# A change to a kernel

A Trainium2 kernel in Tile. Each change is traced through the code before it is run; then its result is given, and at the end why.

## The inputs

From the reference program:

~~~python
kernel_name = 'mk_conv_seq_d4_conv_nchw512_2cd87b'
~~~

The reference program's inputs, by name, type and shape:

~~~text
x: float32 [4, 512, 32, 32]
L0_conv_Wp: float32 [1536, 512]
L0_conv_bp: float32 [1536]
L0_conv_Wo: float32 [512, 512]
L0_conv_bo: float32 [512]
L1_conv_wq: float32 [64, 512]
L1_conv_bq: float32 [64]
L1_conv_wk: float32 [64, 512]
L1_conv_bk: float32 [64]
L1_conv_wv: float32 [512, 512]
L1_conv_bv: float32 [512]
L1_conv_gamma: float32 [1]
L2_conv_norm_w: float32 [512]
L2_conv_w_qkv: float32 [1536, 512]
L2_conv_b_qkv: float32 [1536]
L2_conv_w_proj: float32 [512, 512]
L2_conv_b_proj: float32 [512]
L3_conv_norm_w: float32 [512]
L3_conv_norm_b: float32 [512]
L3_conv_qkv_w: float32 [1536, 512]
L3_conv_qkv_b: float32 [1536]
L3_conv_proj_w: float32 [512, 512]
L3_conv_proj_b: float32 [512]
~~~

## The kernel

This version passes the check below.

~~~python
from contextlib import ExitStack
import numpy as np
import concourse.bacc as bacc
import concourse.bass as bass
import concourse.tile as tile
from concourse import mybir
from concourse._compat import with_exitstack
from concourse.bass_utils import run_bass_kernel_spmd
from concourse.masks import make_identity
F32 = mybir.dt.float32
AF = mybir.ActivationFunctionType
ALU = mybir.AluOpType
AX = mybir.AxisListType
P = 128
B = 4
C = 512
S = 1024
NC = C // P
NT = S // P
TB = 512
NTB = S // TB
QT = TB // P
M = 64
GROUP = 16
COLS = [
    ("bqkv0", 12),
    ("bo0", 4),
    ("nw2", 4),
    ("bqkv2", 12),
    ("bo2", 4),
    ("nw3", 4),
    ("nb3", 4),
    ("bqkv3", 12),
    ("bo3", 4),
]
COL = {}
for _name, _n in COLS:
    COL[_name] = sum(n for _, n in COLS[: len(COL)])
NCOLS = sum(n for _, n in COLS)
@with_exitstack
def conv_seq(ctx: ExitStack, tc: tile.TileContext, d: dict, out: bass.AP):
    nc = tc.nc
    const = ctx.enter_context(tc.tile_pool(name="const", bufs=1))
    xpool = ctx.enter_context(tc.tile_pool(name="xpool", bufs=1))
    wpool = ctx.enter_context(tc.tile_pool(name="wpool", bufs=1))
    work = ctx.enter_context(tc.tile_pool(name="work", bufs=1))
    small = ctx.enter_context(tc.tile_pool(name="small", bufs=4))
    PSUM = bass.MemoryType.PSUM
    ps_acc = ctx.enter_context(tc.tile_pool(name="ps_acc", bufs=2, space=PSUM))
    ps_sc = ctx.enter_context(tc.tile_pool(name="ps_sc", bufs=2, space=PSUM))
    ps_tr = ctx.enter_context(tc.tile_pool(name="ps_tr", bufs=2, space=PSUM))
    def acc_tile():
        return ps_acc.tile([P, TB], F32, tag="acc", name="acc")
    def load_wqkv(src, split=False):
        t = wpool.tile([P, NC, 3 * C], F32, tag="wqkv", name="wqkv")
        v = src.rearrange("(c p) o -> p c o", p=P)
        if split:
            return t, v
        nc.sync.dma_start(t, v)
        return t
    def load_wo(src):
        t = wpool.tile([P, NC, C], F32, tag="wo", name="wo")
        nc.sync.dma_start(t, src.rearrange("(c p) o -> p c o", p=P))
        return t
    xs = [xpool.tile([P, NC, S], F32, tag=f"x{b}", name=f"x{b}") for b in range(B)]
    xin = d["x"].rearrange("b (c p) s -> b p c s", p=P)
    xout = out.rearrange("b (c p) s -> b p c s", p=P)
    cols = const.tile([P, NCOLS], F32, name="cols")
    nc.sync.dma_start(cols, d["cols"])
    wqkv, wview = load_wqkv(d["wqkv0"], split=True)
    for c in range(NC):
        nc.sync.dma_start(xs[0][:, c, :], xin[0, :, c, :])
        nc.sync.dma_start(wqkv[:, c, :], wview[:, c, :])
    wo = load_wo(d["wo0"])
    for b in range(1, B):
        nc.sync.dma_start(xs[b], xin[b])
    wqk1 = work.tile([P, NC, 2 * M], F32, tag="xn", bufs=2, name="wqk1")
    nc.sync.dma_start(wqk1, d["wqk1"].rearrange("(c p) o -> p c o", p=P))
    wv1 = work.tile([P, NC, C], F32, tag="xn", bufs=2, name="wv1")
    nc.sync.dma_start(wv1, d["wv1"].rearrange("(c p) o -> p c o", p=P))
    bq1 = const.tile([M, 1], F32, name="bq1")
    nc.sync.dma_start(bq1, d["bq1"])
    bk1 = const.tile([P, M], F32, name="bk1")
    nc.sync.dma_start(bk1, d["bk1"].partition_broadcast(P))
    gamma = const.tile([P, 1], F32, name="gamma")
    nc.sync.dma_start(gamma, d["gamma"].partition_broadcast(P))
    ident = const.tile([P, P], F32, name="ident")
    make_identity(nc, ident)
    ones = const.tile([P, P], F32, name="ones")
    nc.vector.memset(ones, 1.0)
    eps = const.tile([P, 1], F32, name="eps")
    nc.vector.memset(eps, 1e-5)
    gmat = const.tile([P, P // GROUP, GROUP], F32, name="gmat")
    nc.vector.memset(gmat, 1.0 / GROUP)
    nc.gpsimd.affine_select(
        out=gmat, in_=gmat, pattern=[[-GROUP, P // GROUP], [0, GROUP]],
        compare_op=ALU.is_ge, fill=0.0, base=0, channel_multiplier=1,
    )
    nc.gpsimd.affine_select(
        out=gmat, in_=gmat, pattern=[[GROUP, P // GROUP], [0, GROUP]],
        compare_op=ALU.is_ge, fill=0.0, base=GROUP - 1, channel_multiplier=-1,
    )
    def col(name, c, p0=0, p1=P):
        return cols[p0:p1, COL[name] + c : COL[name] + c + 1]
    def project_qkv(wqkv, bias, scale, src):
        q = work.tile([P, NC, S], F32, tag="q", name="q")
        k = work.tile([P, NC, S], F32, tag="k", name="k")
        v = work.tile([P, NT, C], F32, tag="v", name="v")
        for tb in range(NTB):
            xb = src(tb)
            for o in range(2 * NC):
                ps = acc_tile()
                for c in range(NC):
                    nc.tensor.matmul(
                        ps, lhsT=wqkv[:, c, bass.ts(o, P)], rhs=xb[:, c, :],
                        start=(c == 0), stop=(c == NC - 1),
                    )
                if o < NC:
                    nc.vector.tensor_scalar(
                        q[:, o, bass.ts(tb, TB)], ps, col(bias, o), scale, ALU.add, ALU.mult
                    )
                else:
                    nc.scalar.activation(
                        k[:, o - NC, bass.ts(tb, TB)], ps, AF.Identity, bias=col(bias, o)
                    )
            for t in range(QT):
                ps = acc_tile()
                for c in range(NC):
                    nc.tensor.matmul(
                        ps, lhsT=xb[:, c, bass.ts(t, P)], rhs=wqkv[:, c, 2 * C : 3 * C],
                        start=(c == 0), stop=(c == NC - 1),
                    )
                if t % 2:
                    nc.scalar.copy(v[:, tb * QT + t, :], ps)
                else:
                    nc.vector.tensor_copy(v[:, tb * QT + t, :], ps)
        return q, k, v
    def attention(b, q, k, v, heads, bias, wo, bo, hooks, last):
        hd = C // heads
        nk = max(1, hd // P)
        x = xs[b]
        items = [(qb, h, t) for qb in range(NTB) for h in range(heads) for t in range(QT)]
        probs, pts, ots = {}, {}, {}
        def head_rows(h):
            if hd >= P:
                return [h * nk + i for i in range(nk)], 0, P
            per = P // hd
            return [h // per], (h % per) * hd, (h % per + 1) * hd
        def scores(i):
            qb, h, t = items[i]
            chunks, p0, p1 = head_rows(h)
            ps = ps_sc.tile([P, S], F32, tag="sc", name="sc")
            for half in range(NTB):
                for n, c in enumerate(chunks):
                    nc.tensor.matmul(
                        ps[:, bass.ts(half, TB)],
                        lhsT=q[p0:p1, c, bass.ts(qb * QT + t, P)],
                        rhs=k[p0:p1, c, bass.ts(half, TB)],
                        start=(n == 0), stop=(n == len(chunks) - 1),
                    )
            nmax = small.tile([P, 1], F32, tag="nmax", name="nmax")
            nc.vector.tensor_reduce(nmax, ps, AX.X, ALU.max, negate=True)
            pr = work.tile([P, S], F32, tag="pr", bufs=2, name="pr")
            rs = small.tile([P, 1], F32, tag="rs", name="rs")
            nc.scalar.activation(pr, ps, AF.Exp, bias=nmax, accum_out=rs)
            ri = small.tile([P, 1], F32, tag="ri", name="ri")
            nc.vector.reciprocal(ri, rs)
            nc.vector.tensor_scalar(pr, pr, ri, None, ALU.mult)
            probs[i] = pr
        def transposes(i):
            qb, h, t = items[i]
            if t == 0:
                pts[qb, h] = [
                    work.tile([P, NT // 2, TB], F32, tag="pt", bufs=3, name="pt") for _ in range(2)
                ]
            pr = probs.pop(i)
            for half in range(2):
                ps = ps_tr.tile([P, NT // 2, P], F32, tag="tr", name="tr")
                for j in range(NT // 2):
                    nc.tensor.transpose(ps[:, j, :], pr[:, bass.ts(half * (NT // 2) + j, P)], ident)
                dst = pts[qb, h][half][:, :, bass.ts(t, P)]
                if half:
                    nc.scalar.copy(dst, ps)
                else:
                    nc.vector.tensor_copy(dst, ps)
        def values(qb, h):
            pt = pts.pop((qb, h))
            if h == 0:
                ots[qb] = work.tile([P, NC, TB], F32, tag="ot", name="ot")
            chunks, p0, p1 = head_rows(h)
            for c in chunks:
                ps = acc_tile()
                for j in range(NT):
                    nc.tensor.matmul(
                        ps[p0:p1, :],
                        lhsT=v[:, j, c * P + p0 : c * P + p1],
                        rhs=pt[j // (NT // 2)][:, j % (NT // 2), :],
                        start=(j == 0), stop=(j == NT - 1),
                    )
                nc.scalar.activation(
                    ots[qb][p0:p1, c, :], ps[p0:p1, :], AF.Identity,
                    bias=col(bias, 2 * NC + c, p0, p1),
                )
        def project_out(qb):
            ot = ots.pop(qb)
            for o in range(NC):
                ps = acc_tile()
                for c in range(NC):
                    nc.tensor.matmul(
                        ps, lhsT=wo[:, c, bass.ts(o, P)], rhs=ot[:, c, :],
                        start=(c == 0), stop=(c == NC - 1),
                    )
                xv = x[:, o, bass.ts(qb, TB)]
                nc.vector.scalar_tensor_tensor(xv, ps, col(bo, o), xv, ALU.add, ALU.add)
                if last:
                    nc.sync.dma_start(xout[b, :, o, bass.ts(qb, TB)], xv)
        n, due = len(items), {}
        i = 0
        while i < n + 2 or due:
            if i < n:
                scores(i)
            if 0 <= i - 2 < n:
                transposes(i - 2)
                qb, h, t = items[i - 2]
                if t == QT - 1:
                    due.setdefault(i + 1, []).append((values, (qb, h)))
                    if h == heads - 1:
                        due.setdefault(i + 2, []).append((project_out, (qb,)))
            for f, args in due.pop(i, []):
                f(*args)
            if i in hooks:
                hooks[i]()
            i += 1
    def attention_layer(wqkv, wo, bias, bo, heads, norm=None, after_qkv=None, last=False):
        scale = float(C // heads) ** -0.5
        steps = NTB * heads * QT
        ready = {}
        def normed(b, tb):
            ready[b, tb] = norm(b, tb)
        if norm is not None:
            for tb in range(NTB):
                normed(0, tb)
        for b in range(B):
            if norm is None:
                src = lambda tb: xs[b][:, :, bass.ts(tb, TB)]
            else:
                src = lambda tb: ready.pop((b, tb))
            q, k, v = project_qkv(wqkv, bias, scale, src)
            hooks = {}
            if norm is not None and b + 1 < B:
                for tb in range(NTB):
                    hooks[steps // 2 + tb * steps // 4] = lambda tb=tb: normed(b + 1, tb)
            if b == B - 1 and after_qkv is not None:
                after_qkv()
            attention(b, q, k, v, heads, bias, wo, bo, hooks, last)
    attention_layer(wqkv, wo, "bqkv0", "bo0", heads=8)
    wqkv = load_wqkv(d["wqkv2"])
    wo = load_wo(d["wo2"])
    bv1 = work.tile([P, C], F32, tag="pr", bufs=2, name="bv1")
    nc.sync.dma_start(bv1, d["bv1"].partition_broadcast(P))
    def softplus(z, e, u, l):
        nc.vector.scalar_tensor_tensor(e, z, -1.0, z, ALU.mult, ALU.min)
        nc.scalar.activation(e, e, AF.Exp)
        nc.vector.tensor_scalar(u, e, 1.0, None, ALU.add)
        nc.scalar.activation(l, u, AF.Ln)
        nc.vector.scalar_tensor_tensor(u, u, 1.0, e, ALU.subtract, ALU.subtract)
        nc.vector.tensor_tensor(l, l, u, ALU.subtract)
        nc.vector.scalar_tensor_tensor(z, z, 0.0, l, ALU.max, ALU.add)
    def linear_attention(b):
        x = xs[b]
        qbuf = work.tile([P, NC, S], F32, tag="q", name="qbuf")
        qf = qbuf[:M, 0, :]
        for tb in range(NTB):
            ps = acc_tile()
            for c in range(NC):
                nc.tensor.matmul(
                    ps[:M, :], lhsT=wqk1[:, c, 0:M], rhs=x[:, c, bass.ts(tb, TB)],
                    start=(c == 0), stop=(c == NC - 1),
                )
            nc.scalar.activation(qf[:, bass.ts(tb, TB)], ps[:M, :], AF.Identity, bias=bq1)
        softplus(qf, qbuf[:M, 1, :], qbuf[:M, 2, :], qbuf[:M, 3, :])
        kbuf = work.tile([P, 4, NT, M], F32, tag="k", name="kbuf")
        kf = kbuf[:, 0]
        ps = acc_tile()
        for t in range(NT):
            for c in range(NC):
                nc.tensor.matmul(
                    ps[:, bass.ts(t, M)], lhsT=x[:, c, bass.ts(t, P)], rhs=wqk1[:, c, M : 2 * M],
                    start=(c == 0), stop=(c == NC - 1),
                )
        for t in range(NT):
            nc.vector.tensor_tensor(kf[:, t, :], ps[:, bass.ts(t, M)], bk1, ALU.add)
        softplus(kf, kbuf[:, 1], kbuf[:, 2], kbuf[:, 3])
        v = work.tile([P, NT, C], F32, tag="v", name="v1")
        for t in range(NT):
            ps = acc_tile()
            for c in range(NC):
                nc.tensor.matmul(
                    ps, lhsT=x[:, c, bass.ts(t, P)], rhs=wv1[:, c, :],
                    start=(c == 0), stop=(c == NC - 1),
                )
            nc.vector.tensor_tensor(v[:, t, :], ps, bv1, ALU.add)
        gate = small.tile([P, NC], F32, tag="gate", name="gate")
        gsum = small.tile([P, NC], F32, tag="gsum", name="gsum")
        nc.vector.tensor_reduce(gate, x, AX.X, ALU.max)
        nc.vector.tensor_reduce(gsum, x, AX.X, ALU.add)
        nc.vector.scalar_tensor_tensor(gate, gsum, 1.0 / S, gate, ALU.mult, ALU.add)
        nc.vector.tensor_scalar(gate, gate, gamma, None, ALU.mult)
        kv = work.tile([M, C], F32, tag="pt", bufs=3, name="kv")
        ps = acc_tile()
        for t in range(NT):
            nc.tensor.matmul(
                ps[:M, :], lhsT=kf[:, t, :], rhs=v[:, t, :], start=(t == 0), stop=(t == NT - 1)
            )
        nc.scalar.copy(kv, ps[:M, :])
        ksum = small.tile([M, M], F32, tag="ksum", bufs=2, name="ksum")
        ps = acc_tile()
        for t in range(NT):
            nc.tensor.matmul(
                ps[:M, :M], lhsT=kf[:, t, :], rhs=ones[:, :M], start=(t == 0), stop=(t == NT - 1)
            )
        nc.vector.tensor_scalar(ksum, ps[:M, :M], 1e-6, None, ALU.add)
        for tb in range(NTB):
            qv = qf[:, bass.ts(tb, TB)]
            ps = acc_tile()
            nc.tensor.matmul(ps[:M, :], lhsT=ksum, rhs=qv, start=True, stop=True)
            rd = work.tile([M, TB], F32, tag="pt", bufs=3, name="rd")
            nc.vector.reciprocal(rd, ps[:M, :])
            nc.vector.tensor_tensor(qv, qv, rd, ALU.mult)
            for o in range(NC):
                ps = acc_tile()
                nc.tensor.matmul(ps, lhsT=kv[:, bass.ts(o, P)], rhs=qv, start=True, stop=True)
                xv = x[:, o, bass.ts(tb, TB)]
                nc.vector.scalar_tensor_tensor(
                    xv, ps, gate[:, o : o + 1], xv, ALU.mult, ALU.add
                )
    for b in range(B):
        linear_attention(b)
    def layer_norm(b, tb):
        x = xs[b][:, :, bass.ts(tb, TB)]
        xn = work.tile([P, NC, TB], F32, tag="xn", bufs=2, name="ln")
        mean = acc_tile()
        for c in range(NC):
            nc.tensor.matmul(mean, lhsT=ones, rhs=x[:, c, :], start=(c == 0), stop=(c == NC - 1))
        for c in range(NC):
            nc.vector.scalar_tensor_tensor(
                xn[:, c, :], mean, -1.0 / C, x[:, c, :], ALU.mult, ALU.add
            )
        var = acc_tile()
        for c in range(NC):
            sq = work.tile([P, TB], F32, tag="sq", bufs=2, name="sq")
            nc.scalar.activation(sq, xn[:, c, :], AF.Square)
            nc.tensor.matmul(var, lhsT=ones, rhs=sq, start=(c == 0), stop=(c == NC - 1))
        rstd = work.tile([P, TB], F32, tag="sq", bufs=2, name="rstd")
        nc.scalar.activation(rstd, var, AF.Sqrt, bias=eps, scale=1.0 / C)
        nc.vector.reciprocal(rstd, rstd)
        for c in range(NC):
            nc.vector.scalar_tensor_tensor(
                xn[:, c, :], xn[:, c, :], col("nw2", c), rstd, ALU.mult, ALU.mult
            )
        return xn
    wqkv3 = []
    attention_layer(
        wqkv, wo, "bqkv2", "bo2", heads=1, norm=layer_norm,
        after_qkv=lambda: wqkv3.append(load_wqkv(d["wqkv3"])),
    )
    affine = {}
    def group_norm(b, tb):
        x = xs[b]
        if tb == 0:
            stats = small.tile([P, NC, NTB, nc.vector.BN_STATS_DIM], F32, tag="st", bufs=1, name="st")
            mv = small.tile([P, NC, 2], F32, tag="mv", bufs=1, name="mv")
            for c in range(NC):
                for t in range(NTB):
                    nc.vector.bn_stats(stats[:, c, t, :], x[:, c, bass.ts(t, TB)])
                nc.vector.bn_aggr(mv[:, c, :], stats[:, c, :, :].rearrange("p t s -> p (t s)"))
            g = gmat.rearrange("p a b -> p (a b)")
            ps = acc_tile()
            nc.tensor.matmul(
                ps[:, : 2 * NC], lhsT=g, rhs=mv.rearrange("p c s -> p (c s)"), start=True, stop=True
            )
            gs = small.tile([P, NC, 2], F32, tag="gs", bufs=1, name="gs")
            nc.vector.tensor_copy(gs.rearrange("p c s -> p (c s)"), ps[:, : 2 * NC])
            gm, gv = gs[:, :, 0], gs[:, :, 1]
            dm = small.tile([P, NC], F32, tag="dm", bufs=1, name="dm")
            nc.vector.tensor_tensor(dm, mv[:, :, 0], gm, ALU.subtract)
            nc.vector.tensor_tensor(dm, dm, dm, ALU.mult)
            ps = acc_tile()
            nc.tensor.matmul(ps[:, :NC], lhsT=g, rhs=dm, start=True, stop=True)
            a = small.tile([P, NC], F32, tag="ga", bufs=2, name="ga")
            sh = small.tile([P, NC], F32, tag="gb", bufs=2, name="gb")
            nc.vector.tensor_tensor(a, ps[:, :NC], gv, ALU.add)
            nc.scalar.activation(a, a, AF.Sqrt, bias=eps)
            nc.vector.reciprocal(a, a)
            nc.vector.tensor_tensor(a, a, cols[:, COL["nw3"] : COL["nw3"] + NC], ALU.mult)
            nc.vector.tensor_tensor(sh, gm, a, ALU.mult)
            nc.vector.tensor_tensor(sh, cols[:, COL["nb3"] : COL["nb3"] + NC], sh, ALU.subtract)
            affine[b] = a, sh
        a, sh = affine[b]
        xn = work.tile([P, NC, TB], F32, tag="xn", bufs=2, name="gn")
        for c in range(NC):
            nc.vector.tensor_scalar(
                xn[:, c, :], x[:, c, bass.ts(tb, TB)], a[:, c : c + 1], sh[:, c : c + 1],
                ALU.mult, ALU.add,
            )
        return xn
    wo = load_wo(d["wo3"])
    attention_layer(wqkv3[0], wo, "bqkv3", "bo3", heads=4, norm=group_norm, last=True)
def kernel(**inputs):
    f = {n: np.asarray(a) for n, a in inputs.items()}
    t = lambda a: np.ascontiguousarray(a.T)
    by_part = lambda a: a.reshape(8, 3, 64, -1).transpose(1, 0, 2, 3).reshape(1536, -1)
    vectors = [
        by_part(f["L0_conv_bp"]).ravel(),
        f["L0_conv_bo"],
        f["L2_conv_norm_w"],
        f["L2_conv_b_qkv"],
        f["L2_conv_b_proj"],
        f["L3_conv_norm_w"],
        f["L3_conv_norm_b"],
        f["L3_conv_qkv_b"],
        f["L3_conv_proj_b"],
    ]
    arrays = {
        "x": np.ascontiguousarray(f["x"].reshape(B, C, S)),
        "cols": t(np.concatenate(vectors).reshape(NCOLS, P)),
        "wqkv0": t(by_part(f["L0_conv_Wp"])),
        "wo0": t(f["L0_conv_Wo"]),
        "wqk1": t(np.concatenate([f["L1_conv_wq"], f["L1_conv_wk"]])),
        "wv1": t(f["L1_conv_wv"]),
        "bq1": np.ascontiguousarray(f["L1_conv_bq"].reshape(M, 1)),
        "bk1": np.ascontiguousarray(f["L1_conv_bk"]),
        "bv1": np.ascontiguousarray(f["L1_conv_bv"]),
        "gamma": np.ascontiguousarray(f["L1_conv_gamma"]),
        "wqkv2": t(f["L2_conv_w_qkv"]),
        "wo2": t(f["L2_conv_w_proj"]),
        "wqkv3": t(f["L3_conv_qkv_w"]),
        "wo3": t(f["L3_conv_proj_w"]),
    }
    nc = bacc.Bacc("TRN2", target_bir_lowering=False, num_devices=1)
    d = {
        n: nc.dram_tensor(f"in_{n}", a.shape, mybir.dt.from_np(a.dtype), kind="ExternalInput").ap()
        for n, a in arrays.items()
    }
    out = nc.dram_tensor("out_0", (B, C, S), F32, kind="ExternalOutput").ap()
    with tile.TileContext(nc) as tc:
        conv_seq(tc, d, out)
    r = run_bass_kernel_spmd(nc, [{f"in_{n}": a for n, a in arrays.items()}], core_ids=[0])
    return np.asarray(r.results[0]["out_0"]).reshape(B, C, 32, 32)
~~~

## The check

Each version is built for the chip and then run in the instruction-level simulator with its race detector on. The run must end, and the outputs must be finite and agree with the reference within bounds. A version can fail by a data race, a semaphore race, a deadlock, NaN or inf, wrong values, a read of memory that it has not written, or a refusal by the build. The simulator fills memory that was never written with NaN and refuses most reads of bytes that still belong to an earlier tile. Tile gives a tile its slot at its first write; tiles of one tag take their slots in the order in which the code first writes them, while other ready work may be reordered; a deadlock over slots is found when the kernel is built.

## Change 1, to the kernel above

~~~diff
--- before.py
+++ after.py
@@ -22,6 +22,7 @@
 QT = TB // P
 M = 64
 GROUP = 16
+LIMIT = 1e18
 COLS = [
     ("bqkv0", 12),
     ("bo0", 4),
@@ -38,7 +39,7 @@
     COL[_name] = sum(n for _, n in COLS[: len(COL)])
 NCOLS = sum(n for _, n in COLS)
 @with_exitstack
-def conv_seq(ctx: ExitStack, tc: tile.TileContext, d: dict, out: bass.AP):
+def general_path(ctx: ExitStack, tc: tile.TileContext, d: dict, out: bass.AP):
     nc = tc.nc
     const = ctx.enter_context(tc.tile_pool(name="const", bufs=1))
     xpool = ctx.enter_context(tc.tile_pool(name="xpool", bufs=1))
@@ -406,6 +407,411 @@
         return xn
     wo = load_wo(d["wo3"])
     attention_layer(wqkv3[0], wo, "bqkv3", "bo3", heads=4, norm=group_norm, last=True)
+@with_exitstack
+def plain_path(ctx: ExitStack, tc: tile.TileContext, d: dict, out: bass.AP, count):
+    nc = tc.nc
+    const = ctx.enter_context(tc.tile_pool(name="const", bufs=1))
+    xpool = ctx.enter_context(tc.tile_pool(name="xpool", bufs=1))
+    wpool = ctx.enter_context(tc.tile_pool(name="wpool", bufs=1))
+    work = ctx.enter_context(tc.tile_pool(name="work", bufs=1))
+    small = ctx.enter_context(tc.tile_pool(name="small", bufs=4))
+    PSUM = bass.MemoryType.PSUM
+    ps_acc = ctx.enter_context(tc.tile_pool(name="ps_acc", bufs=4, space=PSUM))
+    ps_sc = ctx.enter_context(tc.tile_pool(name="ps_sc", bufs=2, space=PSUM))
+    def acc_tile():
+        return ps_acc.tile([P, TB], F32, tag="acc", name="acc")
+    def load_wqkv(src, split=False):
+        t = wpool.tile([P, NC, 3 * C], F32, tag="wqkv", name="wqkv")
+        v = src.rearrange("(c p) o -> p c o", p=P)
+        if split:
+            return t, v
+        nc.sync.dma_start(t, v)
+        return t
+    def load_wo(src):
+        t = wpool.tile([P, NC, C], F32, tag="wo", name="wo")
+        nc.sync.dma_start(t, src.rearrange("(c p) o -> p c o", p=P))
+        return t
+    def load_bv(src):
+        t = wpool.tile([P, C], F32, tag="bv", name="bv")
+        nc.sync.dma_start(t, src.partition_broadcast(P))
+        return t
+    xs = [xpool.tile([P, NC, S], F32, tag=f"x{b}", name=f"x{b}") for b in range(B)]
+    xin = d["x"].rearrange("b (c p) s -> b p c s", p=P)
+    xout = out.rearrange("b (c p) s -> b p c s", p=P)
+    cols = const.tile([P, NCOLS], F32, name="cols")
+    nc.sync.dma_start(cols, d["cols"])
+    wqkv, wview = load_wqkv(d["wqkv0"], split=True)
+    for c in range(NC):
+        nc.sync.dma_start(xs[0][:, c, :], xin[0, :, c, :])
+        nc.sync.dma_start(wqkv[:, c, :], wview[:, c, :])
+    bv = load_bv(d["bv0"])
+    wo = load_wo(d["wo0"])
+    for b in range(1, B):
+        nc.sync.dma_start(xs[b], xin[b])
+    wqk1 = work.tile([P, NC, 2 * M], F32, tag="xn", bufs=2, name="wqk1")
+    nc.sync.dma_start(wqk1, d["wqk1"].rearrange("(c p) o -> p c o", p=P))
+    wv1 = work.tile([P, NC, C], F32, tag="xn", bufs=2, name="wv1")
+    nc.sync.dma_start(wv1, d["wv1"].rearrange("(c p) o -> p c o", p=P))
+    bq1 = const.tile([M, 1], F32, name="bq1")
+    nc.sync.dma_start(bq1, d["bq1"])
+    bk1 = const.tile([P, M], F32, name="bk1")
+    nc.sync.dma_start(bk1, d["bk1"].partition_broadcast(P))
+    gamma = const.tile([P, 1], F32, name="gamma")
+    nc.sync.dma_start(gamma, d["gamma"].partition_broadcast(P))
+    ones = const.tile([P, P], F32, name="ones")
+    nc.vector.memset(ones, 1.0)
+    eps = const.tile([P, 1], F32, name="eps")
+    nc.vector.memset(eps, 1e-5)
+    top = const.tile([P, TB], F32, name="top")
+    nc.vector.memset(top, 0.0)
+    gmat = const.tile([P, P // GROUP, GROUP], F32, name="gmat")
+    nc.vector.memset(gmat, 1.0 / GROUP)
+    nc.gpsimd.affine_select(
+        out=gmat, in_=gmat, pattern=[[-GROUP, P // GROUP], [0, GROUP]],
+        compare_op=ALU.is_ge, fill=0.0, base=0, channel_multiplier=1,
+    )
+    nc.gpsimd.affine_select(
+        out=gmat, in_=gmat, pattern=[[GROUP, P // GROUP], [0, GROUP]],
+        compare_op=ALU.is_ge, fill=0.0, base=GROUP - 1, channel_multiplier=-1,
+    )
+    def col(name, c, p0=0, p1=P):
+        return cols[p0:p1, COL[name] + c : COL[name] + c + 1]
+    later = []
+    def tick():
+        for item in later:
+            item[0] -= 1
+        while later and later[0][0] <= 0:
+            later.pop(0)[1]()
+    def project_qkv(wqkv, bv, bias, scale, src):
+        q = work.tile([P, NC, S], F32, tag="q", name="q")
+        k = work.tile([P, NC, S], F32, tag="k", name="k")
+        v = work.tile([P, NT, C], F32, tag="v", name="v")
+        for tb in range(NTB):
+            xb = src(tb)
+            for o in range(2 * NC):
+                ps = acc_tile()
+                for c in range(NC):
+                    nc.tensor.matmul(
+                        ps, lhsT=wqkv[:, c, bass.ts(o, P)], rhs=xb[:, c, :],
+                        start=(c == 0), stop=(c == NC - 1),
+                    )
+                if o < NC:
+                    nc.vector.tensor_scalar(
+                        q[:, o, bass.ts(tb, TB)], ps, col(bias, o), scale, ALU.add, ALU.mult
+                    )
+                else:
+                    nc.scalar.activation(
+                        k[:, o - NC, bass.ts(tb, TB)], ps, AF.Identity, bias=col(bias, o)
+                    )
+                tick()
+            for t in range(QT):
+                ps = acc_tile()
+                for c in range(NC):
+                    nc.tensor.matmul(
+                        ps, lhsT=xb[:, c, bass.ts(t, P)], rhs=wqkv[:, c, 2 * C : 3 * C],
+                        start=(c == 0), stop=(c == NC - 1),
+                    )
+                nc.vector.tensor_tensor(v[:, tb * QT + t, :], ps, bv, ALU.add)
+                tick()
+        return q, k, v
+    def attention(b, q, k, v, heads, wo, bo, hooks, last):
+        hd = C // heads
+        nk = max(1, hd // P)
+        pair = hd < P
+        x = xs[b]
+        groups = NC // nk
+        nsteps = NT if pair else NT // 2
+        steps = [
+            (qb, g, i) for qb in range(NTB) for g in range(groups) for i in range(nsteps)
+        ]
+        pts, accs, outs, ots = {}, {}, {}, {}
+        def scores(n):
+            qb, g, i = steps[n]
+            ps = ps_sc.tile([P, 2, TB], F32, tag="sc", name="sc")
+            for s in range(2):
+                p0, p1 = (s * hd, (s + 1) * hd) if pair else (0, P)
+                j = i if pair else 2 * i + s
+                for m in range(nk):
+                    c = g * nk + m
+                    nc.tensor.matmul(
+                        ps[:, s, :], lhsT=k[p0:p1, c, bass.ts(j, P)],
+                        rhs=q[p0:p1, c, bass.ts(qb, TB)], start=(m == 0), stop=(m == nk - 1),
+                    )
+            pt = work.tile([P, 2, TB], F32, tag="pt", bufs=4, name="pt")
+            nc.scalar.activation(pt, ps, AF.Exp)
+            pts[n] = pt
+            if i == 1:
+                accs[qb, g] = acc = work.tile([P, 2, TB], F32, tag="sum", bufs=2, name="sum")
+                nc.vector.tensor_tensor(acc, pts[n - 1], pt, ALU.add)
+            elif i > 1:
+                acc = accs[qb, g]
+                nc.vector.tensor_tensor(acc, acc, pt, ALU.add)
+            if i == nsteps - 1 and not pair:
+                nc.vector.tensor_tensor(acc[:, 0, :], acc[:, 0, :], acc[:, 1, :], ALU.add)
+        def values(n):
+            qb, g, i = steps[n]
+            pt = pts.pop(n)
+            if i == 0:
+                outs[qb, g] = [acc_tile() for _ in range(nk)]
+            for s in range(2):
+                j = i if pair else 2 * i + s
+                first, final = j == 0, j == NT - 1
+                for m, ps in enumerate(outs[qb, g]):
+                    c0 = (g * nk + m) * P
+                    if pair:
+                        ps = ps[s * hd : (s + 1) * hd, :]
+                        lhsT = v[:, j, c0 + s * hd : c0 + (s + 1) * hd]
+                    else:
+                        lhsT = v[:, j, c0 : c0 + P]
+                    nc.tensor.matmul(ps, lhsT=lhsT, rhs=pt[:, s, :], start=first, stop=final)
+        def normalise(qb, g):
+            acc = accs.pop((qb, g))
+            ps = ps_sc.tile([P, 2, TB], F32, tag="sc", name="rowsum")[:, 0, :]
+            if pair:
+                for s in range(2):
+                    nc.tensor.matmul(
+                        ps[s * hd : (s + 1) * hd, :], lhsT=ones[:, :hd], rhs=acc[:, s, :],
+                        start=True, stop=True,
+                    )
+            else:
+                nc.tensor.matmul(ps, lhsT=ones, rhs=acc[:, 0, :], start=True, stop=True)
+            rd = work.tile([P, TB], F32, tag="sq", bufs=3, name="rd")
+            nc.vector.reciprocal(rd, ps)
+            nc.vector.tensor_tensor(top, top, ps, ALU.max)
+            if g == 0:
+                ots[qb] = work.tile([P, NC, TB], F32, tag="ot", name="ot")
+            for m, o in enumerate(outs.pop((qb, g))):
+                nc.vector.tensor_tensor(ots[qb][:, g * nk + m, :], o, rd, ALU.mult)
+            nc.vector.tensor_tensor(top, top, rd, ALU.max)
+        def project_out(qb):
+            ot = ots.pop(qb)
+            for o in range(NC):
+                ps = acc_tile()
+                for c in range(NC):
+                    nc.tensor.matmul(
+                        ps, lhsT=wo[:, c, bass.ts(o, P)], rhs=ot[:, c, :],
+                        start=(c == 0), stop=(c == NC - 1),
+                    )
+                xv = x[:, o, bass.ts(qb, TB)]
+                nc.vector.scalar_tensor_tensor(xv, ps, col(bo, o), xv, ALU.add, ALU.add)
+                if last:
+                    nc.sync.dma_start(xout[b, :, o, bass.ts(qb, TB)], xv)
+        parts = []
+        for n in range(len(steps) + 2):
+            if n < len(steps):
+                scores(n)
+            if n >= 2:
+                values(n - 2)
+                qb, g, i = steps[n - 2]
+                tick()
+                if i == nsteps - 1:
+                    later.append([1, lambda qb=qb, g=g: normalise(qb, g)])
+                    if g == groups - 1:
+                        later.append([3, lambda qb=qb: project_out(qb)])
+            while parts:
+                parts.pop()()
+            if n in hooks and (rest := hooks[n]()):
+                parts.append(rest)
+    def flush():
+        while later:
+            later.pop(0)[1]()
+    def attention_layer(wqkv, wo, bv, bias, bo, heads, norm=None, after_qkv=None, last=False):
+        scale = float(C // heads) ** -0.5
+        nsteps = NTB * min(heads, NC) * (NT if heads > NC else NT // 2)
+        ready = {}
+        def normed(b, tb):
+            ready[b, tb], rest = norm(b, tb)
+            return rest
+        if norm is not None:
+            for rest in [normed(0, tb) for tb in range(NTB)]:
+                if rest:
+                    rest()
+        for b in range(B):
+            if norm is None:
+                src = lambda tb: xs[b][:, :, bass.ts(tb, TB)]
+            else:
+                src = lambda tb: ready.pop((b, tb))
+            q, k, v = project_qkv(wqkv, bv, bias, scale, src)
+            flush()
+            hooks = {}
+            if norm is not None and b + 1 < B:
+                for tb in range(NTB):
+                    hooks[nsteps // 2 + tb * nsteps // 4] = lambda tb=tb: normed(b + 1, tb)
+            if b == B - 1 and after_qkv is not None:
+                after_qkv()
+            attention(b, q, k, v, heads, wo, bo, hooks, last)
+        flush()
+    attention_layer(wqkv, wo, bv, "bqkv0", "bo0", heads=8)
+    wqkv = load_wqkv(d["wqkv2"])
+    wo = load_wo(d["wo2"])
+    bv1 = load_bv(d["bv1"])
+    def softplus(z, e, u, l):
+        nc.vector.scalar_tensor_tensor(e, z, -1.0, z, ALU.mult, ALU.min)
+        nc.scalar.activation(e, e, AF.Exp)
+        nc.vector.tensor_scalar(u, e, 1.0, None, ALU.add)
+        nc.scalar.activation(l, u, AF.Ln)
+        nc.vector.scalar_tensor_tensor(u, u, 1.0, e, ALU.subtract, ALU.subtract)
+        nc.vector.tensor_tensor(l, l, u, ALU.subtract)
+        nc.vector.scalar_tensor_tensor(z, z, 0.0, l, ALU.max, ALU.add)
+    def linear_attention(b):
+        x = xs[b]
+        qbuf = work.tile([P, NC, S], F32, tag="q", name="qbuf")
+        qf = qbuf[:M, 0, :]
+        for tb in range(NTB):
+            ps = acc_tile()
+            for c in range(NC):
+                nc.tensor.matmul(
+                    ps[:M, :], lhsT=wqk1[:, c, 0:M], rhs=x[:, c, bass.ts(tb, TB)],
+                    start=(c == 0), stop=(c == NC - 1),
+                )
+            nc.scalar.activation(qf[:, bass.ts(tb, TB)], ps[:M, :], AF.Identity, bias=bq1)
+        softplus(qf, qbuf[:M, 1, :], qbuf[:M, 2, :], qbuf[:M, 3, :])
+        kbuf = work.tile([P, 4, NT, M], F32, tag="k", name="kbuf")
+        kf = kbuf[:, 0]
+        ps = acc_tile()
+        for t in range(NT):
+            for c in range(NC):
+                nc.tensor.matmul(
+                    ps[:, bass.ts(t, M)], lhsT=x[:, c, bass.ts(t, P)], rhs=wqk1[:, c, M : 2 * M],
+                    start=(c == 0), stop=(c == NC - 1),
+                )
+        for t in range(NT):
+            nc.vector.tensor_tensor(kf[:, t, :], ps[:, bass.ts(t, M)], bk1, ALU.add)
+        softplus(kf, kbuf[:, 1], kbuf[:, 2], kbuf[:, 3])
+        v = work.tile([P, NT, C], F32, tag="v", name="v1")
+        for t in range(NT):
+            ps = acc_tile()
+            for c in range(NC):
+                nc.tensor.matmul(
+                    ps, lhsT=x[:, c, bass.ts(t, P)], rhs=wv1[:, c, :],
+                    start=(c == 0), stop=(c == NC - 1),
+                )
+            nc.vector.tensor_tensor(v[:, t, :], ps, bv1, ALU.add)
+        gate = small.tile([P, NC], F32, tag="gate", name="gate")
+        gsum = small.tile([P, NC], F32, tag="gsum", name="gsum")
+        nc.vector.tensor_reduce(gate, x, AX.X, ALU.max)
+        nc.vector.tensor_reduce(gsum, x, AX.X, ALU.add)
+        nc.vector.scalar_tensor_tensor(gate, gsum, 1.0 / S, gate, ALU.mult, ALU.add)
+        nc.vector.tensor_scalar(gate, gate, gamma, None, ALU.mult)
+        kv = work.tile([M, C], F32, tag="ot", name="kv")
+        ps = acc_tile()
+        for t in range(NT):
+            nc.tensor.matmul(
+                ps[:M, :], lhsT=kf[:, t, :], rhs=v[:, t, :], start=(t == 0), stop=(t == NT - 1)
+            )
+        nc.scalar.copy(kv, ps[:M, :])
+        ksum = small.tile([M, M], F32, tag="ksum", bufs=2, name="ksum")
+        ps = acc_tile()
+        for t in range(NT):
+            nc.tensor.matmul(
+                ps[:M, :M], lhsT=kf[:, t, :], rhs=ones[:, :M], start=(t == 0), stop=(t == NT - 1)
+            )
+        nc.vector.tensor_scalar(ksum, ps[:M, :M], 1e-6, None, ALU.add)
+        for tb in range(NTB):
+            qv = qf[:, bass.ts(tb, TB)]
+            ps = acc_tile()
+            nc.tensor.matmul(ps[:M, :], lhsT=ksum, rhs=qv, start=True, stop=True)
+            rd = work.tile([M, TB], F32, tag="sq", bufs=3, name="rd")
+            nc.vector.reciprocal(rd, ps[:M, :])
+            nc.vector.tensor_tensor(qv, qv, rd, ALU.mult)
+            for o in range(NC):
+                ps = acc_tile()
+                nc.tensor.matmul(ps, lhsT=kv[:, bass.ts(o, P)], rhs=qv, start=True, stop=True)
+                xv = x[:, o, bass.ts(tb, TB)]
+                nc.vector.scalar_tensor_tensor(
+                    xv, ps, gate[:, o : o + 1], xv, ALU.mult, ALU.add
+                )
+    for b in range(B):
+        linear_attention(b)
+    def layer_norm(b, tb):
+        x = xs[b][:, :, bass.ts(tb, TB)]
+        xn = work.tile([P, NC, TB], F32, tag="xn", bufs=2, name="ln")
+        ps = ps_sc.tile([P, 2, TB], F32, tag="sc", name="lnsums")
+        mean, var = ps[:, 0, :], ps[:, 1, :]
+        for c in range(NC):
+            nc.tensor.matmul(mean, lhsT=ones, rhs=x[:, c, :], start=(c == 0), stop=(c == NC - 1))
+        for c in range(NC):
+            nc.vector.scalar_tensor_tensor(
+                xn[:, c, :], mean, -1.0 / C, x[:, c, :], ALU.mult, ALU.add
+            )
+        def rest():
+            for c in range(NC):
+                sq = work.tile([P, TB], F32, tag="sq", bufs=3, name="sq")
+                nc.scalar.activation(sq, xn[:, c, :], AF.Square)
+                nc.tensor.matmul(var, lhsT=ones, rhs=sq, start=(c == 0), stop=(c == NC - 1))
+            rstd = work.tile([P, TB], F32, tag="sq", bufs=3, name="rstd")
+            nc.scalar.activation(rstd, var, AF.Sqrt, bias=eps, scale=1.0 / C)
+            nc.vector.reciprocal(rstd, rstd)
+            for c in range(NC):
+                nc.vector.scalar_tensor_tensor(
+                    xn[:, c, :], xn[:, c, :], col("nw2", c), rstd, ALU.mult, ALU.mult
+                )
+        return xn, rest
+    bv = load_bv(d["bv2"])
+    wqkv3 = []
+    attention_layer(
+        wqkv, wo, bv, "bqkv2", "bo2", heads=1, norm=layer_norm,
+        after_qkv=lambda: wqkv3.append(load_wqkv(d["wqkv3"])),
+    )
+    affine = {}
+    def group_norm(b, tb):
+        x = xs[b]
+        if tb == 0:
+            stats = small.tile([P, NC, NTB, nc.vector.BN_STATS_DIM], F32, tag="st", bufs=1, name="st")
+            mv = small.tile([P, NC, 2], F32, tag="mv", bufs=1, name="mv")
+            for c in range(NC):
+                for t in range(NTB):
+                    nc.vector.bn_stats(stats[:, c, t, :], x[:, c, bass.ts(t, TB)])
+                nc.vector.bn_aggr(mv[:, c, :], stats[:, c, :, :].rearrange("p t s -> p (t s)"))
+            g = gmat.rearrange("p a b -> p (a b)")
+            ps = acc_tile()
+            nc.tensor.matmul(
+                ps[:, : 2 * NC], lhsT=g, rhs=mv.rearrange("p c s -> p (c s)"), start=True, stop=True
+            )
+            gs = small.tile([P, NC, 2], F32, tag="gs", bufs=1, name="gs")
+            nc.vector.tensor_copy(gs.rearrange("p c s -> p (c s)"), ps[:, : 2 * NC])
+            gm, gv = gs[:, :, 0], gs[:, :, 1]
+            dm = small.tile([P, NC], F32, tag="dm", bufs=1, name="dm")
+            nc.vector.tensor_tensor(dm, mv[:, :, 0], gm, ALU.subtract)
+            nc.vector.tensor_tensor(dm, dm, dm, ALU.mult)
+            ps = acc_tile()
+            nc.tensor.matmul(ps[:, :NC], lhsT=g, rhs=dm, start=True, stop=True)
+            a = small.tile([P, NC], F32, tag="ga", bufs=2, name="ga")
+            sh = small.tile([P, NC], F32, tag="gb", bufs=2, name="gb")
+            nc.vector.tensor_tensor(a, ps[:, :NC], gv, ALU.add)
+            nc.scalar.activation(a, a, AF.Sqrt, bias=eps)
+            nc.vector.reciprocal(a, a)
+            nc.vector.tensor_tensor(a, a, cols[:, COL["nw3"] : COL["nw3"] + NC], ALU.mult)
+            nc.vector.tensor_tensor(sh, gm, a, ALU.mult)
+            nc.vector.tensor_tensor(sh, cols[:, COL["nb3"] : COL["nb3"] + NC], sh, ALU.subtract)
+            affine[b] = a, sh
+        a, sh = affine[b]
+        xn = work.tile([P, NC, TB], F32, tag="xn", bufs=2, name="gn")
+        for c in range(NC):
+            nc.vector.tensor_scalar(
+                xn[:, c, :], x[:, c, bass.ts(tb, TB)], a[:, c : c + 1], sh[:, c : c + 1],
+                ALU.mult, ALU.add,
+            )
+        return xn, None
+    wo = load_wo(d["wo3"])
+    bv = load_bv(d["bv3"])
+    attention_layer(wqkv3[0], wo, bv, "bqkv3", "bo3", heads=4, norm=group_norm, last=True)
+    ok = const.tile([P, TB], F32, name="ok")
+    nc.vector.tensor_scalar(ok, top, LIMIT, None, ALU.is_le)
+    row = const.tile([P, 1], F32, name="row")
+    nc.vector.tensor_reduce(row, ok, AX.X, ALU.min)
+    ps = acc_tile()
+    nc.tensor.matmul(ps[:1, :1], lhsT=row, rhs=ones[:, :1], start=True, stop=True)
+    nc.vector.tensor_copy(count, ps[:1, :1])
+@with_exitstack
+def conv_seq(ctx: ExitStack, tc: tile.TileContext, d: dict, out: bass.AP):
+    nc = tc.nc
+    flag = ctx.enter_context(tc.tile_pool(name="flag", bufs=1))
+    count = flag.tile([1, 1], mybir.dt.int32, name="count")
+    plain_path(tc, d, out, count)
+    good = nc.values_load(count, min_val=0, max_val=P)
+    with tc.If(good < P):
+        general_path(tc, d, out)
 def kernel(**inputs):
     f = {n: np.asarray(a) for n, a in inputs.items()}
     t = lambda a: np.ascontiguousarray(a.T)
@@ -436,6 +842,9 @@
         "wo2": t(f["L2_conv_w_proj"]),
         "wqkv3": t(f["L3_conv_qkv_w"]),
         "wo3": t(f["L3_conv_proj_w"]),
+        "bv0": np.ascontiguousarray(by_part(f["L0_conv_bp"]).ravel()[2 * C :]),
+        "bv2": np.ascontiguousarray(f["L2_conv_b_qkv"][2 * C :]),
+        "bv3": np.ascontiguousarray(f["L3_conv_qkv_b"][2 * C :]),
     }
     nc = bacc.Bacc("TRN2", target_bir_lowering=False, num_devices=1)
     d = {
~~~

### Trace

1. Hunks in order.
- `LIMIT = 1e18` is added, and the old body is renamed `general_path`.
- `plain_path` is new. PSUM: tag `acc` with bufs=4 and tag `sc` with bufs=2 of [P, 2, TB]. SBUF: new tags `bv` and `sum` (2), with `pt` at 4, `sq` at 3 and `ot` at the default bufs=1. Constants `top`, `ok` and `row` are new. A `later` queue with `tick` defers `normalise` and `project_out`.
- The new `conv_seq` holds a `flag` pool with `count`, then runs `plain_path`, `values_load` and a conditional `general_path`.
- The host side adds `bv0`, `bv2` and `bv3`, each of 512 floats.

2. PSUM size. `acc` is 512 fp32, one 2 KiB bank, times 4. `sc` is 4 KiB, two banks, times 2. That makes 8 of the 8 banks. `general_path` uses 2 + 4 + 2 = 8 after the decorator has closed the first set of pools. Each `ps[:, s, :]` is one whole bank, so no matmul output crosses a bank.

3. SBUF size, in bytes per partition, with small tiles rounded to 32.
- Plain path: x 65536; weights 24576 + 8192 + 2048 = 34816; work xn 16384, q/k/v 49152, pt 16384, sum 8192, sq 6144, ot 8192, together 104448. The subtotal is 204800. Constants are about 5760, small about 1184, flag 32. The sum is 211776.
- General path: 65536 + 32768 + work 110592 = 208896, plus about 2144 constants, about 1568 small and 32 flag, which gives 212640.
- 224 KiB less the 16 KiB descriptor scratch is 212992, as the Trainium skill's SBUF page counts it. Both fit, the second narrowly on this rounding.

4. New operands. `nc.vector.tensor_tensor(ots[qb][:, ...], o, rd, ALU.mult)` has one PSUM input and one SBUF input, and `top, top, ps` likewise. `v..., ps, bv` also has a single PSUM input. The Trainium skill's PSUM page allows VectorE at most one PSUM tensor input, and each of these keeps to that. `top` is zeroed by its memset before the first max. `bv` is loaded before layer 0 from `d["bv0"]`, which the host supplies.

5. Layer 0, heads=8: hd=64, nk=1, pair true, groups=4, nsteps=8, 64 steps. `outs[qb, g]` holds one `acc` tile. Group 0 ends at step 7, in trip n=9, where `later.append([1, ...normalise])` follows the tick. Trip n=10 runs scores(10), then values(8), which takes a second `acc` slot, then the tick runs normalise(0,0). At most two accumulators are live out of four. At the end of qb=0, project_out is queued at 3 and runs two ticks after normalise(0,3), while only the one accumulator of (1,0) is held. It has three slots to rotate through. `ot` for qb=1 is first written by normalise(1,0), well after project_out(0). That order drains.

6. Accumulation bits in layer 0: with `ps[s * hd : (s + 1) * hd, :]` the halves are partitions 0–63 and 64–127, which are different quadrants. Each half's `start` clears only its own quadrants, so the halves do not disturb each other.

7. Layer 2, heads=1: hd=512, nk=4, pair false, groups=1, nsteps=NT//2=4, 8 steps in all. Now `outs[qb, g] = [acc_tile() for _ in range(nk)]` takes four `acc` tiles, which is the whole pool. Does the deferred schedule still drain? The trips by hand:
- n=2..5: values(0)..values(3) fill outs[0]. At n=5 the tick precedes the append, so `later` becomes [1, normalise(0)], [3, project_out(0)].
- n=6: scores(6), then values(4) with i=0, which first writes four new `acc` tiles, outs[1]. The tick leaves counts 0 and 2, so normalise(0) is called.
- n=7: values(5); project_out's count is 1.
- n=8: values(6); the count is 0, so project_out(0) is called.
- n=9: values(7); the tick finds nothing; normalise(1) and project_out(1) are queued and the loop ends. They run from later ticks in `project_qkv`, or from `flush`.

8. First question: at n=6 values(4) is written before normalise(0), yet its slots come from outs[0]. normalise(0) needs a row sum in `sc`. scores(6) took its `sc` slot earlier in code order, and its Exp needs a `pt`. Live pts are 4, 5 and 6, three of four, so the Exp runs and frees `sc`. The row-sum matmul can be scheduled ahead of the stalled values(4), normalise(0) multiplies outs[0] into ots[0], and the four `acc` slots become free. outs[1] takes them all. This alone does not lock.

9. Second question: where does project_out(0) get its accumulator? Its `ps = acc_tile()` comes at n=8, after the outs[1] tiles of n=6. Slots of a tag are granted in the order of first writes, so outs[1] holds all four and project_out(0) waits for one of them to be released.
- The reader that ends outs[1] is `nc.vector.tensor_tensor(ots[qb][:, g * nk + m, :], o, rd, ALU.mult)` in normalise(1).
- That line's output is `ots[qb] = work.tile([P, NC, TB], F32, tag="ot", name="ot")`, in pool `work` with bufs=1. Its first write needs the slot of ots[0].
- ots[0] is released only when `rhs=ot[:, c, :]` of project_out(0) has been read by its matmuls, and their output `ps` is the tile that has no slot.
So project_out(0) waits for an `acc` slot, that slot waits for normalise(1), normalise(1) waits for `ot`, and `ot` waits for project_out(0).

10. Can reordering break the cycle? Moving normalise(1) earlier does not help: even its m=0 multiply writes ots[1], so not one of the four accumulators is freed first. Moving project_out(0) ahead of outs[1] would break the order within the tag `acc`. The row sum lives in `sc` and frees nothing in `acc`. The cycle already occurs at b=0 in layer 2 and does not depend on data.

11. Remaining places. In layer 3, nk=1 as in step 5, so its accumulators rotate. The final count: `ok` is 1 where `top <= LIMIT`, the row minimum follows, and a matmul with `ones[:, :1]` sums 128 rows, giving at most 128 inside `max_val=P`. `count` lives in `flag`, which outlasts `plain_path`. Exp without the row maximum depends on score size, which the printed inputs do not show. The conditional general path reloads its inputs and rewrites `out`.

12. Weighing: the cycle of step 9 holds on every schedule that keeps order within a tag, and it is met while the build assigns slots, before any value is computed. The narrow SBUF total of step 3 is only a possible refusal, and overflow without the maximum is only a possible later fault. The forecast is a deadlock over `acc` (four slots) and `ot` (one slot) in the single-head layer.

Verdict before the run: it deadlocks (chance of passing: 4 in 100).

### Result

The version deadlocked.

~~~text
DeadlockException: Deadlock detected!
Tile wqkv_5514 (needed by I-5515, InstDMACopy from kernel.py::428) is waiting for a slot of tag 'wqkv' (without tag= or offset=, a tile's tag is its name) of pool 'wpool' (bufs=1); all of that tag's slots are held by wqkv_3246.
Tile wo_5756 (needed by I-5757, InstDMACopy from kernel.py::432) is waiting for a slot of tag 'wo' (without tag= or offset=, a tile's tag is its name) of pool 'wpool' (bufs=1); all of that tag's slots are held by wo_3248.
Tile bv_5758 (needed by I-5759, InstDMACopy from kernel.py::436) is waiting for a slot of tag 'bv' (without tag= or offset=, a tile's tag is its name) of pool 'wpool' (bufs=1); all of that tag's slots are held by bv_3972.
Tile acc_4410 (needed by I-4411, InstMatmult from kernel.py::591) is waiting for a slot of tag 'acc' (without tag= or offset=, a tile's tag is its name) of pool 'ps_acc' (bufs=4); all of that tag's slots are held by acc_4329, acc_4330, acc_4331, acc_4332.
Tile ot_4456 (needed by I-4457, InstTensorTensor from kernel.py::584) is waiting for a slot of tag 'ot' (without tag= or offset=, a tile's tag is its name) of pool 'work' (bufs=1); all of that tag's slots are held by ot_4346.
If the tiles on a line above must be live at the same time, raise bufs= for their tag or give some of them another tag.
  line 855, in kernel: with tile.TileContext(nc) as tc:
~~~

## Trying a fix

Step 9 found this fault: `acc_4410` at line 591 is `project_out(0)`'s accumulator, `acc_4329` to `acc_4332` are `outs[1]`, and `ot_4456` waits for `ot_4346`. The `wqkv`, `wo` and `bv` lines follow. When `nk == NC`, pending work must precede new accumulators; another `ot` slot exceeds step 3's space.

~~~diff
--- before.py
+++ after.py
@@ -553,4 +553,6 @@
             pt = pts.pop(n)
             if i == 0:
+                if nk == NC:
+                    flush()
                 outs[qb, g] = [acc_tile() for _ in range(nk)]
             for s in range(2):
~~~

At n=6 `flush` writes `normalise(0)` and then `project_out(0)` before `outs[1]`, so both `acc` and `ot` are released in order. At n=2 the queue is already empty. `normalise(1)` later finds `ot` free, even though the next projection's first tile is written before it. Layers 0 and 3 keep their schedule. No space is added. The unshifted Exp and `values_load` with the conditional path remain untested risks. Chance of passing: 79 in 100.

The patched version passed the check.

The pass confirms the cycle of step 9 and its cure for the check; the patched version was not run on a chip. "pending work must precede new accumulators" is too strong: `project_out` could take its tiles from `ps_sc`, and then `ot` is freed without an `acc` slot. The early `flush` gives up the two further trips for which the single-head layer deferred `project_out(0)`. The pass does not show whether `general_path` was taken.

## Why change 1 failed

The deciding rule, from the statement of the check, is that tiles of one tag are first written in code order; the four and one slots come from the two `bufs`. Before the change, the single-head layer wrote `project_out` of the first block at `i` = 7 and `values` of the second at `i` = 10. The projection thus got its accumulators first and freed the single `ot`. `values` also took its accumulators one chunk at a time.

On a chip. The build stops while the instructions are being ordered, so no program exists and nothing reaches a chip.

The trace in hindsight. Step 9 decided it, with the trips that step 7 supplied: n=6 for outs[1] and n=8 for `project_out(0)`. Step 8's claim that the first normalise gets through holds, since the message shows an `ot` tile already in its slot. The doubts of steps 3 and 11, the narrow SBUF total and the Exp without the row maximum, stand unchanged in the patched version, so for this check neither stopped it. The `wqkv`, `wo` and `bv` waits were not forecast, but they add no separate cause.

To carry over. When work is deferred past later first writes of the same tag, check whether those later tiles can fill that tag's slots while the reader that would release them needs a slot, of any tag, that only the deferred work can free. Repeat the count for each layer shape, since here only the case where `nk` equals `bufs` locks.
